# A change to a kernel

A Trainium2 kernel in raw Bass. Each change is traced through the code before it is run; then its result is given, and at the end why.

## The inputs

The reference program's inputs, by name, type and shape:

~~~text
x: float32 [3125, 128]
src: int32 [100000]
dst: int32 [100000]
L0_gnn_Wl0: float32 [128, 256]
L0_gnn_bl0: float32 [256]
L0_gnn_Wr0: float32 [128, 256]
L0_gnn_Wl1: float32 [256, 128]
L0_gnn_bl1: float32 [128]
L0_gnn_Wr1: float32 [256, 128]
L0_gnn_scale0: float32 []
L0_gnn_scale1: float32 []
L1_gnn_in_W: float32 [128, 128]
L1_gnn_in_b: float32 [128]
L1_gnn_dn_W: float32 [3, 128, 128]
L1_gnn_dn_b: float32 [3, 128]
L1_gnn_dn_g: float32 [3, 128]
L1_gnn_dn_beta: float32 [3, 128]
L1_gnn_pool_w: float32 [3, 128]
L1_gnn_bot_W: float32 [128, 128]
L1_gnn_bot_b: float32 [128]
L1_gnn_up_W: float32 [3, 256, 128]
L1_gnn_up_b: float32 [3, 128]
L1_gnn_up_g: float32 [3, 128]
L1_gnn_up_beta: float32 [3, 128]
L1_gnn_out_W: float32 [128, 128]
L1_gnn_out_b: float32 [128]
~~~

## The kernel

This version passes the check below. Parts that the changes do not touch are left out, as marked.

~~~python
from contextlib import ExitStack
import concourse.bass as bass
from concourse import mybir
ALU = mybir.AluOpType
ACT = mybir.ActivationFunctionType
AX = mybir.AxisListType
F32 = mybir.dt.float32
F16 = mybir.dt.float16
BF16 = mybir.dt.bfloat16
FP8 = mybir.dt.float8e4
I32 = mybir.dt.int32
U32 = mybir.dt.uint32
P = 128
NODES, FEAT, EDGES = 3125, 128, 100000
TILES = -(-NODES // P)
TAIL = NODES - (TILES - 1) * P
PAD = TILES * P
BLOCKS = 7
BLOCK = 448
COLS = BLOCKS * BLOCK
assert NODES <= COLS <= PAD
WIN = 8
# ... lines 23 to 35 left out
BATCH_PAIRS = BATCH // 2
# ... lines 37 to 40 left out
BLOCK_BATCHES = BLOCK // (BATCH * WIN)
FIRST_SUMS = 4
# ... lines 43 to 45 left out
CHECK_LAG = 4
FITS = 7
EP, EC = 125, 800
DMA = 16
# ... lines 50 to 65 left out
PACKINGS = 2
LEVEL_TILES = tuple(-(-n // P) for n in LAYOUT_NODES)
PITCH = (PAD,) + tuple(n + P for n in LAYOUT_NODES[1:])
COL_BLOCKS = (tuple((b * BLOCK, BLOCK) for b in range(BLOCKS)), ((0, 391), (391, 391), (782, 390), (1172, 390))) + (((0, 391), (391, 390)),) * 2
PASSES = (((0, 4), (4, 6), (6, BLOCKS)), ((0, 2), (2, 3), (3, 4)), ((0, 1), (1, 2)), ((0, 1), (1, 2)))
X_PARTS = ((4 * P, HALF, NODES), (3 * P, 8 * P, LEVEL_NODES[1]), (2 * P, LEVEL_NODES[2]))
MOST_DEGREE_ROOT = 20.0
assert MOST_DEGREE_ROOT ** 2 > SLOTS + 1
# ... lines 74 to 79 stand in the diff
    return [(t, min(3, tiles - t)) for t in range(0, tiles, 3)]
def gather_groups(level):
    return fours(LEVEL_TILES[level + 1])
def store_groups(level):
    return {13: [(0, 5), (5, 4), (9, 4)], 7: [(0, 4), (4, 3)]}[LEVEL_TILES[level + 1]]
def half_units(level):
    units = []
    for g, (m0, n) in enumerate(store_groups(level)):
# ... lines 88 to 99 left out
def before(counts, i):
    return sum(counts[:i])
# ... lines 102 to 111 left out
WHOLE_STEPS = (4096, 256, 16, 1)
INDEX_STEPS = WHOLE_STEPS[1:]
def score_keys(level):
    return [(2 * level + half, WHOLE_STEPS) for half in range(2)]
def tie_keys(level):
    return [k for lv in range(level - 1, -1, -1) for k in score_keys(lv)] + [(6, INDEX_STEPS)]
def gnn_kernel(nc, a, out):
    with ExitStack() as ctx:
        def sb(name, shape, dt):
            return ctx.enter_context(nc.sbuf_tensor(name, shape, dt))
        def sem(name):
            return ctx.enter_context(nc.semaphore(name))
        def dram(name, shape, dt):
            return nc.dram_tensor(name, shape, dt, kind="Internal").ap()
        edges = dram("edges", (EDGES,), I32)
        edge_table = dram("edge_table", (ROWS, SLOTS), I32)
        dk_dram = dram("dk_dram", (4, 2 * TILES, P), F32)
# ... lines 129 to 135 stand in the diff
        region1, region2 = region12[:, 0:6400], region12[:, 6400:12800]
        region34 = sb("region34", [P, 12800], F32)
        parts, region3 = region34[:, 0:6400], region34[:, 6400:12800]
# ... lines 139 to 151 left out
        slot_parts = sb("slot_parts", [P, 2, TILES], I32)
# ... lines 153 to 156 left out
        node_of = sb("node_of", [P, 3, LEVEL_TILES[1]], U32)
        d_up = sb("d_up", [P, PACKINGS, LEVEL_TILES[1]], F32)
# ... lines 159 to 172 left out
        keys = sb("keys", [P, 7, TILES], F32)
# ... lines 174 to 179 left out
        block_stats = keys[:, 0:2, :].rearrange("p k t -> p (k t)")[:, 0:6 * BLOCKS].rearrange("p (b k) -> p b k", k=6)
        flag = sb("flag", [P, 1], I32)
        tie = sb("tie", [P, 1], I32)
# ... lines 183 to 185 left out
        words = adj[:, :].bitcast(F32)
        gen_cols = words[:, 0:COLS]
        gen_hot = words[:, 3200:3200 + COLS // 2].bitcast(BF16)
        gen_rows = words[:, 4800:5056].bitcast(F16)
        gen_kept = words[:, 5100:8300].bitcast(F16).rearrange("p (t c) -> p t c", t=TILES)
        gen_degrees = words[:, 8300:8300 + PAD]
        gen_src = words[:, 11500:11501].bitcast(I32)
        gen_spare = words[:, 11504:11505]
        gen_all_src, gen_all_dst = (words[:, 12000 + EC * k:12000 + EC * (k + 1)].bitcast(I32) for k in range(2))
        gen_dst_f = words[:, 11502:11503]
        gen_nodes = words[:, 11510:11510 + TILES]
# ... lines 197 to 220 left out
        new_squares = region3[:, 5008:5008 + 3 * BLOCK].rearrange("p (r n) -> p r n", r=3)
# ... lines 222 to 230 left out
        dst_in, src_in, packed = (region1[0:EP, EC * k:EC * (k + 1)].bitcast(I32) for k in range(3))
        last_window, last_f = region1[0:EP, 3456:3456 + LASTS].bitcast(I32), region1[0:EP, 3488:3488 + LASTS]
# ... lines 233 to 235 left out
        edge_rows = region2[:, 3200:3200 + GROUPS * SLOTS].bitcast(I32).rearrange("p (g s) -> p g s", g=GROUPS)
# ... lines 237 to 245 left out
        adj_words = adj[:, :].bitcast(U32).rearrange("p (t n) -> p t n", t=TILES)
        def r34(at, words):
# ... lines 248 to 262 stand in the diff
        level_agg = {("in", 0): agg_t, ("dn", 0): agg_t, ("dn", 1): r34(1664, 1562), ("dn", 2): r34(3100, 781), ("bot", 3): r34(2100, 781),
                     ("up", 2): r34(3100, 781), ("up", 1): r34(1664, 1562), ("up", 0): r34(1664, COLS), ("out", 0): agg_t}
        level_squares = {("dn", 0): squares, ("dn", 1): r34(3354, 1562), ("dn", 2): r34(3881, 781),
                         ("up", 2): r34(3881, 781), ("up", 1): r34(3354, 1562), ("up", 0): r34(4800, COLS)}
        level_parts = [r34(at, n * P).bitcast(F16).rearrange("p (t k f) -> p t k f", t=n, k=2) for at, n in zip((0, 0, 0, 1100), LEVEL_TILES)]
        level_d = [d_all, r34(6618, 1562), r34(6618, 781), r34(6618, 781)]
        level_diag = [None] + [r34(at, n * P).rearrange("p (t n) -> p t n", t=n) for at, n in ((8180, 13), (7400, 7), (7400, 7))]
        up_diag = r34(11100, 13 * P).rearrange("p (t n) -> p t n", t=13)
# ... lines 271 to 277 stand in the diff
        abs_in = r34(11200, P).rearrange("p (s f) -> p s f", s=1)
        abs_up = r34(11200, 2 * P).rearrange("p (s f) -> p s f", s=2)
        psum = ctx.enter_context(nc.psum_tensor("psum", [P, 8, 512], F32))
# ... lines 281 to 348 left out
        totals_in = sem("totals_in")
        totals_out = sem("totals_out")
        hw_ready = sem("hw_ready")
        hw_kept = sem("hw_kept")
        hi_ready = sem("hi_ready")
        lo_ready = sem("lo_ready")
# ... lines 355 to 361 stand in the diff
        final_ready = sem("final_ready")
        final_turned = sem("final_turned")
        w2_ready = sem("w2_ready")
        stored = sem("stored")
        more_consts = sem("more_consts")
        adj_stored = sem("adj_stored")
        node_rows_out = sem("node_rows_out")
        keys_ready = sem("keys_ready")
        nodes_stored = sem("nodes_stored")
        tile_counted = sem("tile_counted")
        counts_out = sem("counts_out")
        ranks_ready = sem("ranks_ready")
        picks_ready = sem("picks_ready")
# ... lines 375 to 380 stand in the diff
        dve_turn_done = sem("dve_turn_done")
        act_turned = sem("act_turned")
        dve_turned = sem("dve_turned")
# ... lines 384 to 421 left out
        C_TILES = [LEVEL_TILES[c[1] + (c[0] == "up" and c[1] < PACKINGS)] for c in CONVS]
# ... lines 423 to 425 left out
        X_ENDS = [tuple(COL_BLOCKS[0][b1 - 1][0] + BLOCK for _, b1 in PASSES[0]) if c[0] == "in" else () if c[0] == "out"
# ... lines 427 to 430 left out
        ups = [i for i, c in enumerate(CONVS) if c[0] == "up" and c[1] < PACKINGS]
        ACT_TURNS, DVE_TURNS = ([turn_counts(lv)[e][1] for lv in range(PACKINGS)] for e in range(2))
# ... lines 433 to 435 left out
        SKIP_GROUPS = [len((threes if lv == 0 else fours)(LEVEL_TILES[lv])) for lv in range(PACKINGS)]
# ... lines 437 to 443 left out
        SRC_GATHERS = [[n for _, n in store_groups(lv)] + [0] * 3 for lv in range(PACKINGS)]
        ROW_GATHERS = [[len(range(2 * g, min(2 * g + 2, LEVEL_TILES[lv + 1]))) for g in range(7)] for lv in range(PACKINGS)]
        HALF_STORES = [[len(half_parts(lv)) * ((len(store_groups(lv)) + 1 - k) // 2) for k in range(2)] for lv in range(PACKINGS)]
        def x_arrived(i, t):
            return before(C_X, i) + 1 + sum(end <= t * P for end in X_ENDS[i][:-1])
        def src_arrived(level, g):
            return DMA * sum(SRC_GATHERS[lv][g] for lv in range(level + 1))
        def rows_arrived(turn, g):
            return DMA * sum(ROW_GATHERS[k][g] for k in range(turn + 1))
        def half_saved(level, g):
            return DMA * (before([h[g % 2] for h in HALF_STORES], level) + len(half_parts(level)) * (g // 2 + 1))
        def src_block(level, m):
            at, words = gathered_src[level]
            return region12[:, at + m * words:at + (m + 1) * words]
        def dst_block(level, n):
# ... lines 459 to 465 stand in the diff
            return LEVEL_TILES[level] * 2 * (b1 - b0)
        def half_rows(level, g):
            words = store_groups(level)[g][1] * P // 4
            return r34(half_at[level][g % 2], LEVEL_TILES[level] * words).rearrange("p (d w) -> p d w", w=words)
        def turn_unit(level, u):
# ... lines 471 to 473 left out
            if u < len(halves):
                g, d0, count, at, n = halves[u]
                to = half_rows(level, g).bitcast(FP8)[:, d0:d0 + count, at * P:(at + n) * P]
                return e, k, bank, to, psum[:, bank, 0:count * n * P].rearrange("p (d n) -> p d n", d=count)
            n, g = full_units(level)[u - len(halves)]
            m0, count = gather_groups(level)[g]
            to = packed_adj[level + 1][:, m0:m0 + count, n * P:(n + 1) * P]
            return e, k, bank, to, psum[:, bank, 0:count * P].rearrange("p (d n) -> p d n", d=count)
# ... lines 482 to 499 left out
        def _(sp):
# ... lines 501 to 514 left out
            def store_tiles(t0, t1):
                sp.dma_start(out[t0 * P:t1 * P, :].rearrange("(t p) f -> p t f", p=P),
                             nodebuf[:, t0 * P:t1 * P].rearrange("p (t f) -> p t f", f=FEAT)).then_inc(stored, DMA)
# ... lines 518 to 525 stand in the diff
                sp.dma_start(dk_dram[0], dk_rows).then_inc(dk_out, DMA)
                sp.wait_ge(dk_out, DMA)
                row = dk_dram[0].rearrange("(v t) p -> v (t p)", v=2)
                sp.wait_ge(proj_done, 2 * TILES)
                sp.wait_ge(blocks_out, BLOCKS * FIRST_UNIT)
                sp.dma_start(d_all, row[0:1, 0:COLS].broadcast_to((P, COLS))).then_inc(db_in, DMA)
# ... lines 532 to 538 stand in the diff
                            last = max(u for u, unit in enumerate(units) if unit[0] == g and unit[1] < d1) + 1
                            sp.wait_ge(act_turned, before(ACT_TURNS, lv) + (last + 1) // 2)
                            sp.wait_ge(dve_turned, before(DVE_TURNS, lv) + last // 2)
                            sp.dma_start(half_table[lv].rearrange("(d p) w -> p d w", p=P)[:, d0:d1, m0 * P // 4:(m0 + n) * P // 4],
                                         half_rows(lv, g).bitcast(I32)[:, d0:d1, :]).then_inc(half_stored[g % 2], DMA)
                    if lv < PACKINGS - 1:
                        sp.wait_ge(act_turned, before(ACT_TURNS, lv + 1))
                        sp.wait_ge(dve_turned, before(DVE_TURNS, lv + 1))
                        sp.dma_start(adj_table[lv + 1].rearrange("(t p) w -> p t w", p=P), packed_adj[lv + 1].bitcast(I32)).then_inc(adj_stored, DMA)
# ... lines 548 to 588 left out
        def _(pool):
# ... lines 590 to 604 left out
            for n, step in enumerate(WHOLE_STEPS):
                pool.iota(steps_iota[:, n, :], pattern=[[step, FAN]], base=-sum(WHOLE_STEPS[:n]), channel_multiplier=0,
                          allow_small_or_imprecise_dtypes=True).then_inc(consts_ready, 1)
            pool.iota(keys[:, 6, :], pattern=[[-P, TILES]], base=4095, channel_multiplier=-1,
# ... lines 609 to 627 left out
            with pool.If(general < 1):
                def gather(to, table, rows, signal):
                    pool.indirect_dma_start(out=to, out_offset=None, in_=table,
                                            in_offset=bass.IndirectOffsetOnAxis(ap=rows, axis=0)).then_inc(signal, DMA)
                pool.wait_ge(node_rows_out, L_RAW[0])
# ... lines 633 to 645 stand in the diff
                        gather(dst_block(lv, n).bitcast(I32), half_table[lv], node_of[:, lv, n:n + 1], rows_gathered[n // 2])
                for t, signal in enumerate(UP_SIGNALS):
                    if t == 0:
# ... lines 649 to 653 left out
                    gather(up_block(0, t).bitcast(I32), adj_table[0], node_of[:, 0, t:t + 1], up_gathered[signal])
# ... lines 655 to 708 left out
        def _(dve):
            steps = [0]
            def step(ins):
                ins.then_inc(dve_step, 1)
                steps[0] += 1
                dve.wait_ge(dve_step, steps[0])
            def rsqrt(to, of, half):
                v = nc.vector
                step(v.tensor_scalar(half.bitcast(I32), of.bitcast(I32), 1, None, ALU.logical_shift_right))
                step(v.tensor_scalar(to.bitcast(I32), half.bitcast(I32), -1.0, RSQRT_MAGIC, ALU.mult, ALU.add))
                for _ in range(3):
                    step(v.tensor_tensor(half, to, to, ALU.mult))
                    step(v.scalar_tensor_tensor(half, half, -0.5, of, ALU.mult, ALU.mult))
                    step(v.scalar_tensor_tensor(to, half, 1.5, to, ALU.add, ALU.mult))
# ... lines 723 to 728 left out
            def layernorm(src, to, junk, n):
# ... lines 730 to 738 left out
                return nc.vector.scalar_tensor_tensor(tiles(to), tiles(src), 0.0, per_node(inv), ALU.max, ALU.mult)
            def fit_powers(c0, c1, psum_cols):
# ... lines 741 to 743 left out
                step(nc.vector.tensor_scalar(bits.bitcast(I32), bits.bitcast(I32), 0x7F800000, None, ALU.bitwise_and))
                step(nc.vector.tensor_scalar(f.bitcast(I32), bits.bitcast(I32), -1.0, float(268 << 23), ALU.mult, ALU.add))
                step(nc.vector.tensor_scalar(u.bitcast(I32), f.bitcast(I32), -1.0, float(254 + 3 << 23), ALU.mult, ALU.add))
# ... lines 747 to 786 left out
            def edge_keys(g):
                dve.wait_ge(gathered[g], DMA)
                low, high, dest = (work[k].bitcast(I32) for k in range(3))
# ... lines 790 to 838 left out
            def general_degrees(level):
# ... lines 840 to 843 left out
                for b in range(BLOCKS):
                    nc.vector.tensor_copy(gen_degrees[:, b * BLOCK:(b + 1) * BLOCK], psum[:, b, 0:BLOCK]).then_inc(gen_degrees_back, 1)
# ... lines 846 to 865 left out
            def first_agg(to):
                return lambda b: nc.vector.tensor_scalar(to[:, b * BLOCK:(b + 1) * BLOCK], psum[:, b, 0:BLOCK],
                                                         1.0 / (UNIT_SCALE * COUNT), None, ALU.mult)
            def project(layer, width, bias, factor, to):
                for t in range(TILES):
# ... lines 871 to 874 left out
                    nc.vector.scalar_tensor_tensor(to[:, t, :], psum[:, t % 4, 0:width], factor[:, t:t + 1], tmp,
# ... lines 876 to 894 left out
            step(nc.vector.tensor_scalar(magnitude.bitcast(I32), vecs[:].bitcast(I32), 0x7FFFFFFF, None, ALU.bitwise_and))
# ... lines 896 to 904 left out
            nc.vector.tensor_scalar(abs_w.bitcast(I32), weights[:].bitcast(I32), 0x7FFFFFFF, None, ALU.bitwise_and).then_inc(abs_ready, 1)
# ... lines 906 to 930 left out
            def tanh(to, x, p, x2):
# ... lines 932 to 938 left out
                step(v.tensor_scalar(to, x2, TANH_Q[0], None, ALU.mult))
                for c in TANH_Q[1:-1]:
                    step(v.scalar_tensor_tensor(to, to, c, x2, ALU.add, ALU.mult))
                step(v.tensor_scalar(to, to, TANH_Q[-1], None, ALU.add))
                step(v.reciprocal(x2, to))
                step(v.tensor_tensor(to, p, x2, ALU.mult))
                step(v.tensor_scalar(to, to, BELOW_1, -BELOW_1, ALU.min, ALU.max))
                step(v.tensor_scalar(p, x, TANH_CLAMP, 1.0 - BELOW_1, ALU.is_ge, ALU.mult))
                step(v.tensor_tensor(to, to, p, ALU.add))
                step(v.tensor_scalar(p, x, -TANH_CLAMP, 1.0 - BELOW_1, ALU.is_le, ALU.mult))
                step(v.tensor_tensor(to, to, p, ALU.subtract))
            def second_layer(norm1):
# ... lines 951 to 953 left out
                for b0, b1 in ((0, 4), (4, BLOCKS)):
                    blocks_of(2, b0, b1, first_agg(agg1t[:, 1, :]))
                    for b in range(b0, b1):
                        dve.wait_ge(sq_ready, 2 * BLOCKS + b + 1)
                        block = agg_squares[:, b * BLOCK:(b + 1) * BLOCK]
# ... lines 959 to 1004 left out
            def first_layer():
# ... lines 1006 to 1016 left out
                step(v.tensor_copy(total, psum[:, 7, BLOCK:BLOCK + TILES]))
# ... lines 1018 to 1053 left out
            def layers(by_edges):
# ... lines 1055 to 1115 left out
                def choose(level):
# ... lines 1117 to 1123 left out
                    sign, bits = p.bitcast(I32), th.bitcast(I32)
# ... lines 1125 to 1127 left out
                    step(v.tensor_scalar(keys[:, 2 * level, :], sign, 32769.0, None, ALU.add))
                    step(v.tensor_scalar(sign, bits, 0xFFFF, None, ALU.bitwise_and))
                    step(v.tensor_scalar(keys[:, 2 * level + 1, :], sign, 1.0, None, ALU.add))
# ... lines 1131 to 1135 left out
                    def narrow(which, steps, step, total):
                        step(v.tensor_tensor(key, keys[:, which, :], equal, ALU.mult))
                        skipped = len(WHOLE_STEPS) - len(steps)
                        step(v.memset(base, 1.0 + sum(WHOLE_STEPS[:skipped])))
                        for n, size in enumerate(steps):
                            step(v.scalar_tensor_tensor(
                                compare_buf, key.rearrange("p (o t) -> p o t", o=1).broadcast_to((P, FAN, TILES)), base,
                                steps_iota[:, skipped + n, :].rearrange("p (j o) -> p j o", o=1).broadcast_to((P, FAN, TILES)),
                                ALU.subtract, ALU.is_ge))
                            total(v.tensor_reduce(search[:, 16:16 + FAN], compare_buf, AX.X, ALU.add))
                            step(v.tensor_scalar(search[:, 48:48 + FAN], psum[:, 7, 0:FAN], need, 0.0, ALU.is_ge, ALU.add, accum_out=count))
                            step(v.scalar_tensor_tensor(base, count, float(size), base, ALU.mult, ALU.add))
                        step(v.tensor_scalar(base, base, -float(sum(WHOLE_STEPS)), None, ALU.add))
                        step(v.tensor_scalar(above, key, base, 0.0, ALU.is_gt, ALU.add, accum_out=search[:, 16:17]))
                        total(v.tensor_scalar(equal, key, base, 0.0, ALU.is_equal, ALU.add, accum_out=search[:, 17:18]))
                        step(v.tensor_tensor(chosen, chosen, above, ALU.add))
                        step(v.tensor_tensor(need, need, psum[:, 7, 0:1], ALU.subtract))
# ... lines 1153 to 1156 left out
                    for which, steps in score_keys(level):
                        narrow(which, steps, step, total)
# ... lines 1159 to 1161 left out
                    with dve.If(tied > 0):
                        tie_counts = [0, 0]
                        def tie_link(ins):
# ... lines 1165 to 1167 left out
                        def tie_total(ins):
# ... lines 1169 to 1171 left out
                        for which, steps in tie_keys(level):
                            narrow(which, steps, tie_link, tie_total)
# ... lines 1174 to 1177 left out
                for i, (kind, level, slot, slots, norm) in enumerate(CONVS):
# ... lines 1179 to 1182 left out
                    if i in UNSCALED:
                        step(v.tensor_reduce(bounds[:, slot:slot + 1], nodes_t, AX.X, ALU.max, apply_absolute_value=True))
                        v.tensor_scalar(abs_w.bitcast(I32), weights[:].bitcast(I32), 0x7FFFFFFF, None, ALU.bitwise_and).then_inc(abs_ready, 1)
# ... lines 1186 to 1205 left out
                    blocks_of(unit, 0, BLOCKS, lambda b: v.scalar_tensor_tensor(
                        agg_t[:, b * BLOCK:(b + 1) * BLOCK], psum[:, b, 0:BLOCK], unfit[:, i:i + 1], d_all[:, b * BLOCK:(b + 1) * BLOCK],
# ... lines 1208 to 1221 left out
                    else:
# ... lines 1223 to 1227 left out
                        for c0, c1 in halves(level):
                            if level == 0:
                                v.tensor_scalar(agg_t[:, c0:c1], agg_t[:, c0:c1], minus_mean, None, ALU.add).then_inc(v_centered, 1)
                            else:
                                v.scalar_tensor_tensor(agg_t[:, c0:c1], agg_t[:, c0:c1], minus_mean, kept[:, c0:c1],
                                                       ALU.add, ALU.mult).then_inc(v_centered, 1)
                        normed = sum(c[4] is not None for c in CONVS[:i]) + 1
# ... lines 1235 to 1239 left out
                        for h, (c0, c1) in enumerate(halves(level)):
                            dve.wait_ge(relu_done, 2 * normed - 1 + h)
# ... lines 1242 to 1255 left out
            def unet():
# ... lines 1257 to 1266 left out
                def turn(level):
                    for u in range(1, turns(level), 2):
                        e, k, bank, to, source = turn_unit(level, u)
# ... lines 1270 to 1275 left out
                        v.tensor_copy(to, source, saturate=False).then_inc(dve_turned, 1)
                def pick(level):
# ... lines 1278 to 1280 left out
                    at = search_at[level]
                    compare = r34(at, FAN * tiles_here).rearrange("p (j t) -> p j t", j=FAN)
                    at += FAN * tiles_here
                    equal, key, above, chosen = (r34(at + k * tiles_here, tiles_here) for k in range(4))
# ... lines 1285 to 1290 left out
                    else:
                        dve.wait_ge(node_rows_out, before(L_RAW, level + 1))
                        step(v.tensor_scalar(x, node_rows[level][:, :, P], pool_norm[:, level:level + 1], None, ALU.mult))
                    tanh(th, x, p, x2)
                    step(v.tensor_scalar(th, th, 0.0, None, ALU.add))
                    sign, bits = p.bitcast(I32), th.bitcast(I32)
                    key_hi, key_lo = (node_rows[level][:, :, P + k] for k in range(2))
# ... lines 1298 to 1302 left out
                    step(v.tensor_scalar(key_lo, sign, 1.0, None, ALU.add))
                    if level == 0:
                        v.tensor_copy(node_rows[0][:, :, P + 3], dcol[:, 0, 0, :])
# ... lines 1306 to 1312 stand in the diff
                    step(v.tensor_copy(equal, kept))
                    step(v.memset(chosen, 0.0))
                    step(v.memset(need, float(LEVEL_NODES[level + 1])))
                    def narrow(source, steps, step, total):
                        step(v.tensor_tensor(key, source, equal, ALU.mult))
                        skipped = len(WHOLE_STEPS) - len(steps)
                        step(v.memset(base, 1.0 + sum(WHOLE_STEPS[:skipped])))
                        for n, size in enumerate(steps):
                            step(v.scalar_tensor_tensor(
                                compare, key.rearrange("p (o t) -> p o t", o=1).broadcast_to((P, FAN, tiles_here)), base,
                                steps_iota[:, skipped + n, :].rearrange("p (j o) -> p j o", o=1).broadcast_to((P, FAN, tiles_here)),
                                ALU.subtract, ALU.is_ge))
                            total(v.tensor_reduce(search[:, 16:16 + FAN], compare, AX.X, ALU.add))
                            step(v.tensor_scalar(search[:, 48:48 + FAN], psum[:, 7, 0:FAN], need, 0.0, ALU.is_ge, ALU.add, accum_out=count))
                            step(v.scalar_tensor_tensor(base, count, float(size), base, ALU.mult, ALU.add))
                        step(v.tensor_scalar(base, base, -float(sum(WHOLE_STEPS)), None, ALU.add))
                        step(v.tensor_scalar(above, key, base, 0.0, ALU.is_gt, ALU.add, accum_out=search[:, 16:17]))
                        total(v.tensor_scalar(equal, key, base, 0.0, ALU.is_equal, ALU.add, accum_out=search[:, 17:18]))
                        step(v.tensor_tensor(chosen, chosen, above, ALU.add))
                        step(v.tensor_tensor(need, need, psum[:, 7, 0:1], ALU.subtract))
# ... lines 1333 to 1342 left out
                    narrow(key_hi, WHOLE_STEPS, step, total)
                    narrow(key_lo, WHOLE_STEPS, step, total)
# ... lines 1345 to 1347 left out
                    with dve.If(tied > 0):
                        tie_counts = [0, 0]
                        def tie_link(ins):
# ... lines 1351 to 1353 left out
                        def tie_total(ins):
                            ins.then_inc(tie_in[level], 1)
                            tie_counts[1] += 1
                            dve.wait_ge(tie_out[level], tie_counts[1])
# ... lines 1358 to 1364 stand in the diff
                    v.tensor_copy(kept16[:, 0:tiles_here], chosen).then_inc(kept_ready, 1)
                    dve.wait_ge(kept_ready, level + 2)
                    if level == PACKINGS:
# ... lines 1368 to 1378 left out
                    picks = r34(picks_at[level], pairs * P).bitcast(BF16).rearrange("p (t n i) -> p t n i", n=P, i=2)
# ... lines 1380 to 1391 left out
                    v.tensor_tensor(node_of[:, level, 0:packed_tiles], above_tiles, psum[:, 6, packed_tiles:2 * packed_tiles], ALU.add
# ... lines 1393 to 1400 left out
                for lv in range(1, PACKINGS + 1):
# ... lines 1402 to 1416 left out
                def fit_first():
                    v.tensor_scalar(abs_in.bitcast(I32), weights[:, in_slot:in_slot + 1, :].bitcast(I32), 0x7FFFFFFF, None, ALU.bitwise_and
# ... lines 1419 to 1423 left out
                for i, (kind, level, slot, slots, norm) in enumerate(CONVS):
                    n_tiles = LEVEL_TILES[level]
                    x, agg = level_x[level], level_agg[kind, level]
                    d_row = late_d if kind in ("up", "out") and level == 0 else level_d[level]
                    if i in POOLED:
                        pick(level - 1)
                        if level <= PACKINGS:
                            turn(level - 1)
                        packed_degrees(level)
                    if i == 5:
                        step(v.tensor_reduce(bounds[:, slot:slot + 1], level_x[3][:, 0:LAYOUT_NODES[3]], AX.X, ALU.max, apply_absolute_value=True))
                        v.tensor_scalar(abs_up.bitcast(I32), weights[:, slot:slot + 2, :].bitcast(I32), 0x7FFFFFFF, None, ALU.bitwise_and).then_inc(abs_ready, 1)
# ... lines 1436 to 1439 left out
                    d_src = d_up[:, level, :] if i in ups else dcol[:, level, 0, :]
                    for t in range(n_src):
                        bank = 4 + t // 4 % 4
                        dve.wait_ge(hi_ready, before(C_TILES, i) + (t + 1 if i in POOLED else min(t - t % 4 + 4, n_src)))
                        source = packed_rows[level][:, t, 0:P] if i in POOLED else psum[:, bank, (t % 4) * P:(t % 4 + 1) * P]
# ... lines 1445 to 1451 stand in the diff
                        v.tensor_tensor(diag, ident[:].rearrange("p (o n) -> p o n", o=1).broadcast_to((P, n_tiles, P)), d_col,
                                        ALU.mult).then_inc(d_diag_ready, 1)
                        if i == 3:
# ... lines 1455 to 1523 left out
        def _(act):
# ... lines 1525 to 1566 left out
            adj_dests = adj[:, :].rearrange("p (t n) -> p t n", t=TILES)
# ... lines 1568 to 1574 left out
            def first_sums(b):
                act.wait_ge(sums0_done, b + 1)
                nc.scalar.activation(agg0t[:, b * BLOCK:(b + 1) * BLOCK], psum[:, 6 + b % 2, 0:BLOCK], ACT.Copy,
                                     scale=1.0 / (UNIT_SCALE * COUNT)).then_inc(sums0_out, 1)
            def sum_squares(b):
                c0, c1 = b * BLOCK, (b + 1) * BLOCK if b < BLOCKS - 1 else PAD
                act.wait_ge(sums0_out, b + 1)
                nc.scalar.activation(squares[:, c0:c1], agg0t[:, c0:c1], ACT.Square).then_inc(sq_ready, 1)
            for q in range(PAIRS):
# ... lines 1584 to 1587 left out
                b, at = divmod(q - 2 * BATCH_PAIRS * BLOCK_BATCHES - FIRST_SUMS, BATCH_PAIRS * BLOCK_BATCHES)
                if b >= 0 and at == 0:
                    first_sums(b)
                if b >= 0 and at == 1:
                    sum_squares(b)
                n, at = divmod(q + 1 - 2 * BATCH_PAIRS - CHECK_LAG, 2 * BATCH_PAIRS)
                if n >= 0 and at == 0:
# ... lines 1595 to 1665 left out
            with act.If(general < 1):
# ... lines 1667 to 1670 left out
                for b in range(2 * BLOCKS):
                    act.wait_ge(blocks_out, BLOCKS + b + 1)
                    m, c0 = b // BLOCKS, b % BLOCKS * BLOCK
                    if b >= BLOCKS + 3:
                        act.wait_ge(squares_added, b - BLOCKS - 2)
                    nc.scalar.activation(agg_squares[:, c0:c0 + BLOCK] if m == 0 else new_squares[:, b % BLOCKS % 3, :], agg1t[:, m, c0:c0 + BLOCK],
# ... lines 1677 to 1704 left out
                copy = lambda to, source, **k: nc.scalar.activation(to, source, ACT.Copy, **k)
# ... lines 1706 to 1715 left out
                def take_skip(p):
                    level, b0, b1, bank = SKIP_PASSES[p]
                    to = skip_stage if p < 2 else skip_total[level]
                    act.wait_ge(skip_summed, p + 1)
                    for b in range(b0, b1):
                        c0, width = COL_BLOCKS[level][b]
                        copy(to[:, c0:c0 + width], psum[:, bank + b - b0, 0:width], scale=unfit[:, SKIP_CONV[level]:SKIP_CONV[level] + 1]).then_inc(skip_out, 1)
                    if p == 2:
                        copy(skip_total[0][:, 0:4 * BLOCK], skip_stage).then_inc(skip_out, 1)
                normed = 0
                for i, (kind, level, slot, slots, norm) in enumerate(CONVS):
                    n_tiles = LEVEL_TILES[level]
                    x, agg = level_x[level], level_agg[kind, level]
                    if i in POOLED:
# ... lines 1730 to 1733 left out
                        for g, (t0, n) in enumerate((fours if below == 0 else threes)(LEVEL_TILES[below])):
                            act.wait_ge(hw_kept, before(L_RAW, below) + g + 1)
                            if below == 0:
                                copy(node_rows[0][:, t0:t0 + n, 0:P], psum[:, 3 + g % RAW_RING, 0:n * P].rearrange("p (t f) -> p t f", f=P)
                                     ).then_inc(node_rows_out, 1)
                            else:
                                copy(node_rows[below][:, t0:t0 + n, 0:P + 1], scored_group(below, g, n)).then_inc(node_rows_out, 1)
                        take_skip((0, 2, 3)[below])
                        for u in range(0, turns(below) if below < PACKINGS else 0, 2):
                            e, k, bank, to, source = turn_unit(below, u)
# ... lines 1744 to 1748 left out
                            if u < len(half_units(below)) and half_units(below)[u][0] >= 2:
                                g = half_units(below)[u][0]
                                act.wait_ge(half_stored[g % 2], half_saved(below, g - 2))
# ... lines 1752 to 1758 stand in the diff
                    d_src = d_up[:, level, :] if i in ups else dcol[:, level, 0, :]
                    for t in range(C_TILES[i]):
                        if i in POOLED:
                            source = packed_rows[level][:, t, 0:P]
# ... lines 1763 to 1776 left out
            with act.Else():
# ... lines 1778 to 1781 left out
                for i, (kind, level, slot, slots, norm) in enumerate(CONVS):
# ... lines 1783 to 1795 left out
                    if norm is not None:
                        normed += 1
                        for h, (c0, c1) in enumerate(halves(level)):
                            act.wait_ge(v_centered, 2 * normed - 1 + h)
# ... lines 1800 to 1804 left out
                        for h, (c0, c1) in enumerate(halves(level)):
                            nc.scalar.activation(nodes_t[:, c0:c1], agg_t[:, c0:c1], ACT.Relu, bias=vecs[:, beta:beta + 1],
                                                 scale=bn[:, 3:4]).then_inc(relu_done, 1)
# ... lines 1808 to 1817 left out
        def _(pe):
# ... lines 1819 to 1846 left out
            def first_sums(b, n0, n1):
# ... lines 1848 to 1851 left out
                for n in range(n0, n1):
                    t, k = n // 2, n % 2
                    last = pe.matmul(psum[:, 6 + b % 2, 0:BLOCK], parts0[:, t, k, :],
                                     adj[:, t * PAD + b * BLOCK:t * PAD + (b + 1) * BLOCK], start=(n == 0), stop=(n == 2 * TILES - 1))
                if n1 == 2 * TILES:
                    last.then_inc(sums0_done, 1)
            def sum_norms(t0, t1):
                pe.wait_ge(sq_ready, min(BLOCKS, -(-t1 * P // BLOCK)))
                for t in range(t0, t1):
                    last = pe.matmul(psum[:, 7, BLOCK + t:BLOCK + t + 1], squares[:, t * P:(t + 1) * P], ones[:, 0:1], start=True, stop=True)
# ... lines 1862 to 1866 left out
            for q in range(PAIRS):
# ... lines 1868 to 1872 left out
                for i in range(2):
# ... lines 1874 to 1877 left out
                    t, at = divmod(WIN * (2 * q + i), P)
                    loops = psum[:, q % BUILD_BANKS, i * KEYS:(i + 1) * KEYS].rearrange("p (j t) -> p j t", t=TILES)[:, :, t]
                    last = pe.matmul(loops, ident16[:], ident16[:, at:at + WIN], start=False, stop=True)
                last.then_inc(pair_done, 1)
                b, at = divmod(q - block_pairs - FIRST_SUMS, block_pairs)
                if b >= 0 and at < TILES:
                    first_sums(b, SUMS_PER_PAIR * at, SUMS_PER_PAIR * (at + 1))
                    sums = b * 2 * TILES + SUMS_PER_PAIR * (at + 1)
# ... lines 1886 to 1893 left out
            def general_sum(n, weight, rows):
                first = n * GEN_STEPS
                def products(lhs, k_rows, begin, end):
                    for k in range(len(lhs)):
                        for b in range(BLOCKS):
                            last = pe.matmul(psum[:, b, 0:BLOCK], lhs[k], gen_hot[0:k_rows, b * BLOCK:(b + 1) * BLOCK],
# ... lines 1900 to 1924 left out
            def fast_aggregate(unit, weight, ready, first, products=None, between=None):
                for half, (b0, b1) in enumerate(((0, 4), (4, BLOCKS))):
# ... lines 1927 to 1930 left out
                    for t in range(TILES):
# ... lines 1932 to 1935 left out
                        for k in range(2):
                            for b in range(b0, b1):
                                last = pe.matmul(psum[:, b, 0:BLOCK], weight(t, k),
                                                 adj[:, t * PAD + b * BLOCK:t * PAD + (b + 1) * BLOCK],
# ... lines 1940 to 1959 left out
            def degree_sums(level, by_edges):
# ... lines 1961 to 1975 left out
                else:
                    for d in range(TILES):
                        for t in range(TILES):
                            last = pe.matmul(psum[:, 7, d:d + 1], adj[:, t * PAD + d * P:t * PAD + (d + 1) * P], kept16[:, t:t + 1],
# ... lines 1980 to 2067 left out
            def layers(by_edges):
# ... lines 2069 to 2113 left out
                for i, (kind, level, slot, slots, norm) in enumerate(CONVS):
# ... lines 2115 to 2118 left out
                    else:
                        pe.wait_ge(xt_half, sum(c[4] is not None for c in CONVS[:i]))
# ... lines 2121 to 2159 left out
                    pe.wait_ge(weights_fit, len(CONVS) - len(UNSCALED) + sum(u <= i for u in UNSCALED))
# ... lines 2161 to 2204 left out
            def skip_sums(p, n0, n1):
                level, b0, b1, bank = SKIP_PASSES[p]
                blocks = b1 - b0
                for n in range(n0, n1):
# ... lines 2209 to 2213 left out
                    rows = adj[:, t * PAD + c0:t * PAD + c0 + width] if level == 0 else packed_adj[1][:, t, c0:c0 + width]
# ... lines 2215 to 2220 left out
            def pack(level, below, b_tiles, n_tiles, groups):
# ... lines 2222 to 2232 left out
                picks = r34(picks_at[below], -(-b_tiles // 2) * P).bitcast(BF16).rearrange("p (t n i) -> p t n i", n=P, i=2)
                for t in range(b_tiles):
                    last = pe.matmul(psum[:, 6, 0:2 * n_tiles].rearrange("p (k m) -> p k m", k=2), picks[:, t // 2, :, t % 2], found[:, t, :, 0:n_tiles],
# ... lines 2236 to 2243 left out
                def sum_degrees(n):
# ... lines 2245 to 2251 left out
                    for m in range(n_tiles):
                        last = pe.matmul(psum[:, 6, 64 + n:65 + n], packed_adj[level][:, m, n * P:(n + 1) * P],
                                         ones_col[:] if m < n_tiles - 1 else last_real[:, below:level],
                                         start=(m == 0), stop=(m == n_tiles - 1))
                    return last
                for u in range(turns(below)):
# ... lines 2258 to 2268 left out
                    if u < len(halves):
                        g, d0, count, m_at, n = halves[u]
                        m0 = store_groups(below)[g][0] + m_at
                        pe.wait_ge(src_gathered[g], src_arrived(below, g))
                        for d in range(d0, d0 + count):
                            for m in range(m0, m0 + n):
                                at = ((d - d0) * n + m - m0) * P
                                last = pe.matmul(psum[:, bank, at:at + P], src_block(below, m).bitcast(FP8)[:, d * P:(d + 1) * P], ident_h[:],
# ... lines 2277 to 2287 left out
                sum_degrees(n_tiles - 2)
                sum_degrees(n_tiles - 1).then_inc(packed_deg, 1)
# ... lines 2290 to 2298 left out
            def spin(count):
                for n in range(count):
                    pe.matmul(psum[:, 7, 32:32 + BLOCK], ident_h[:], adj[:, 0:BLOCK], start=True, stop=True)
            def unet():
# ... lines 2303 to 2305 left out
                for i, (kind, level, slot, slots, norm) in enumerate(CONVS):
                    n_tiles, here = LEVEL_TILES[level], level_parts[level]
                    groups = fours(n_tiles)
# ... lines 2309 to 2317 left out
                    if i in POOLED:
# ... lines 2319 to 2354 left out
                        if below == PACKINGS:
                            pe.wait_ge(skip_out, SKIP_OUT[3])
                            pe.wait_ge(node_rows_out, before(L_RAW, level))
                            for d in range(n_tiles):
                                for t in range(n_tiles):
                                    last = pe.matmul(psum[:, 6, 64 + d:65 + d], packed_adj[level][:, t, d * P:(d + 1) * P], kept16[:, t:t + 1],
                                                     start=(t == 0), stop=(t == n_tiles - 1))
                            last.then_inc(packed_deg, 1)
                        else:
                            pack(level, below, b_tiles, n_tiles, groups)
# ... lines 2365 to 2375 left out
                    def products(g):
# ... lines 2377 to 2381 left out
                        for t in range(t0, t0 + n):
                            at = psum[:, 4 + g % 4, (t - t0) * P:(t - t0 + 1) * P]
                            if kind == "up" and i not in ups:
                                pe.wait_ge(xt_ready, whole)
                                pe.matmul(at, level_x[level][:, t * P:(t + 1) * P], weights[:, slot + 1, :], start=True, stop=False)
                                last = pe.matmul(at, level_x[level + 1][:, t * P:(t + 1) * P], weights[:, slot, :], start=False, stop=True)
# ... lines 2388 to 2456 left out
~~~

## The check

Each version is built for the chip and then run in the instruction-level simulator with its race detector on. The run must end, and the outputs must be finite and agree with the reference within bounds. A version can fail by a data race, a semaphore race, a deadlock, NaN or inf, wrong values, a read of memory that it has not written, or a refusal by the build. The simulator fills memory that was never written with NaN and refuses most reads of bytes that still belong to an earlier tile.

## Change 1, to the kernel above

~~~diff
--- before.py
+++ after.py
@@ -74,6 +74,8 @@
 TURN_BANKS = 3
 ROW = (PAD, 13 * P, 7 * P, 4 * P)
 NODE_ROW = (P + 4, P + 6, P + 6)
+BOTH_ROW = 944
+assert BOTH_ROW >= PAD // 4 + NODE_ROW[0]
 def fours(tiles):
     return [(t, min(4, tiles - t)) for t in range(0, tiles, 4)]
 def threes(tiles):
@@ -129,7 +131,8 @@
         xs_dram = dram("xs_dram", (3, P, PAD), F32)
         adj_table = [dram(f"adj_table{lv}", (LEVEL_TILES[lv] * P, ROW[lv] // 4), I32) for lv in range(PACKINGS)]
         half_table = [dram(f"half_table{lv}", (LEVEL_TILES[lv] * P, ROW[lv + 1] // 4), I32) for lv in range(PACKINGS)]
-        node_table = [dram(f"node_table{lv}", (LEVEL_TILES[lv] * P, NODE_ROW[lv]), F32) for lv in range(PACKINGS)]
+        both_table = dram("both_table", (LEVEL_TILES[0] * P, BOTH_ROW), F32)
+        node_table = [None] + [dram(f"node_table{lv}", (LEVEL_TILES[lv] * P, NODE_ROW[lv]), F32) for lv in range(1, PACKINGS)]
         gen_table = {n: dram(f"gen_table{n}", (PAD, n), F16) for n in (256, 512)}
         adj = sb("adj", [P, TILES * PAD], FP8)
         region12 = sb("region12", [P, 12800], F32)
@@ -248,15 +251,17 @@
             return region34[:, at:at + words]
         def fp8_rows(at, words):
             return region12[:, at:at + words].bitcast(FP8)
-        gathered_src = [(0, 800), (0, 416), (0, 224)]
+        gathered_src = [(0, BOTH_ROW), (0, 416), (0, 224)]
         gathered_dst = [(0, 416), (2912, 224), (896, 128)]
         packed_adj = [None] + [fp8_rows(at, LEVEL_TILES[lv] * ROW[lv] // 4).rearrange("p (t n) -> p t n", n=ROW[lv])
                                for lv, at in ((1, 5408), (2, 10816))]
         packed_adj.append(packed_adj[2])
-        half_at = ((3828, 7828), (6618, 8282), (6618, 7514))
+        half_at = ((3808, 7808), (6618, 8282), (6618, 7514))
         node_rows = [r34(0, LEVEL_TILES[lv] * NODE_ROW[lv]).rearrange("p (t f) -> p t f", f=NODE_ROW[lv]) for lv in range(3)]
         packed_rows = [None] + [r34(at, LEVEL_TILES[lv] * NODE_ROW[lv - 1]).rearrange("p (t f) -> p t f", f=NODE_ROW[lv - 1])
-                                for lv, at in ((1, 11028), (2, 2100))] + [node_rows[2]]
+                                for lv, at in ((1, 1664), (2, 2100))] + [node_rows[2]]
+        gathered_rows = region12[:, 0:LEVEL_TILES[1] * BOTH_ROW].rearrange("p (t w) -> p t w", w=BOTH_ROW)[:, :, PAD // 4:PAD // 4 + NODE_ROW[0]]
+        packed_keys = keys[:, 2:6, 0:LEVEL_TILES[1]].rearrange("p k t -> p t k")
         search_at = (3328, 1768, 952)
         picks_at = (11028, 3100, 1100)
         level_x = [nodes_t, r34(4928, PITCH[1]), r34(8300, PITCH[2]), r34(3100, PITCH[3])]
@@ -271,7 +276,7 @@
         late_d = r34(9664, COLS)
         skip_raw = r34(9530, 13 * P)
         skip_parts = [ap.bitcast(F16).rearrange("p (t k f) -> p t k f", t=n, k=2) for ap, n in ((nodebuf[:], TILES), (r34(4928, 13 * P), 13))]
-        skip_stage = region12[:, 10816:10816 + 4 * BLOCK]
+        skip_stage = r34(11008, 4 * BLOCK)
         skip_total = [nodebuf[:, 0:COLS], r34(9530, LAYOUT_NODES[1])]
         up_block_at = ((2912, 3712, 4512, 10816, 11616, 0, 800, 1600, 5408, 6208, 7008, 7808, 8608), tuple(416 * m for m in range(7)))
         out_bias = r34(4800, P)
@@ -355,7 +360,6 @@
         v_centered = sem("v_centered")
         v_squared = sem("v_squared")
         coef_ready = sem("coef_ready")
-        relu_done = sem("relu_done")
         xs_out = sem("xs_out")
         weights_fit = sem("weights_fit")
         xs_in = sem("xs_in")
@@ -375,6 +379,7 @@
         nodes_found = sem("nodes_found")
         nodes_known = sem("nodes_known")
         nodes_gathered = sem("nodes_gathered")
+        rows_moved = relu_done = sem("rows_moved_or_relu_done")
         rows_gathered = [sem(f"rows_gathered{n}") for n in range(len(SUMS))]
         src_gathered, up_gathered = rows_gathered[7:10], rows_gathered[10:16]
         act_turn_done = sem("act_turn_done")
@@ -459,7 +464,7 @@
             at, words = gathered_dst[level]
             return region12[:, at + n * words:at + (n + 1) * words]
         def up_block(level, t):
-            at, words = up_block_at[level][t], gathered_src[level][1]
+            at, words = up_block_at[level][t], ROW[level] // 4
             return region12[:, at:at + words]
         def skip_sizes(p):
             level, b0, b1, bank = SKIP_PASSES[p]
@@ -518,8 +523,10 @@
             def store_tail():
                 sp.dma_start(out[whole:NODES, :], nodebuf[0:TAIL, whole:PAD]).then_inc(stored, DMA)
             with sp.If(general < 1):
-                sp.dma_start(adj_table[0].rearrange("(t p) w -> p t w", p=P),
-                             adj[:, :].bitcast(I32).rearrange("p (t w) -> p t w", t=TILES)).then_inc(adj_stored, DMA)
+                adj_rows = adj[:, :].bitcast(I32).rearrange("p (t w) -> p t w", t=TILES)
+                both_rows = both_table.rearrange("(t p) w -> p t w", p=P)
+                sp.dma_start(both_rows[:, :, 0:PAD // 4].bitcast(I32), adj_rows).then_inc(adj_stored, DMA)
+                sp.dma_start(adj_table[0].rearrange("(t p) w -> p t w", p=P), adj_rows).then_inc(adj_stored, DMA)
                 sp.wait_ge(centered, 3)
                 sp.dma_start(xs_dram[0], nodebuf[:]).then_inc(xs_out, DMA)
                 sp.wait_ge(dkrows_ready, 1)
@@ -532,7 +539,8 @@
                 for lv in range(PACKINGS):
                     sp.wait_ge(node_rows_out, before(L_RAW, lv + 1))
                     sp.wait_ge(keys_ready, lv + 1)
-                    sp.dma_start(node_table[lv].rearrange("(t p) f -> p t f", p=P), node_rows[lv]).then_inc(nodes_stored, DMA)
+                    to = both_rows[:, :, PAD // 4:PAD // 4 + NODE_ROW[0]] if lv == 0 else node_table[lv].rearrange("(t p) f -> p t f", p=P)
+                    sp.dma_start(to, node_rows[lv]).then_inc(nodes_stored, DMA)
                     units = half_units(lv)
                     for g, (m0, n) in enumerate(store_groups(lv)):
                         for d0, d1 in half_parts(lv):
@@ -633,13 +641,25 @@
                 for lv in range(PACKINGS):
                     tiles_up = LEVEL_TILES[lv + 1]
                     pool.wait_ge(nodes_known, lv + 1)
-                    pool.wait_ge(adj_stored, DMA * (lv + 1))
+                    pool.wait_ge(adj_stored, DMA * (1 if lv == 0 else 3))
+                    if lv == 0:
+                        pool.wait_ge(nodes_stored, DMA)
                     for g, (m0, n) in enumerate(store_groups(lv)):
                         for m in range(m0, m0 + n):
-                            gather(src_block(lv, m).bitcast(I32), adj_table[lv], node_of[:, lv, m:m + 1], src_gathered[g])
-                    pool.wait_ge(nodes_stored, DMA * (lv + 1))
-                    for m in range(tiles_up):
-                        gather(packed_rows[lv + 1][:, m, :], node_table[lv], node_of[:, lv, m:m + 1], nodes_gathered)
+                            if lv == 0:
+                                gather(src_block(0, m), both_table, node_of[:, 0, m:m + 1], src_gathered[g])
+                            else:
+                                gather(src_block(lv, m).bitcast(I32), adj_table[lv], node_of[:, lv, m:m + 1], src_gathered[g])
+                    if lv == 0:
+                        for g in range(len(store_groups(0))):
+                            pool.wait_ge(src_gathered[g], src_arrived(0, g))
+                        pool.tensor_copy(packed_rows[1][:, :, 0:P], gathered_rows[:, :, 0:P]).then_inc(rows_moved, 1)
+                        pool.tensor_copy(packed_keys, gathered_rows[:, :, P:P + 4]).then_inc(rows_moved, 1)
+                        pool.wait_ge(rows_moved, 2)
+                    else:
+                        pool.wait_ge(nodes_stored, DMA * (lv + 1))
+                        for m in range(tiles_up):
+                            gather(packed_rows[lv + 1][:, m, :], node_table[lv], node_of[:, lv, m:m + 1], nodes_gathered)
                     for g in range(len(store_groups(lv))):
                         pool.wait_ge(half_stored[g % 2], half_saved(lv, g))
                     for n in range(tiles_up):
@@ -1306,7 +1326,7 @@
                         v.tensor_copy(node_rows[0][:, :, P + 2], keys[:, 6, :]).then_inc(keys_ready, 1)
                     elif level == 1:
                         v.tensor_copy(node_rows[1][:, :, P + 5], dcol[:, 1, 0, 0:tiles_here])
-                        v.tensor_copy(node_rows[1][:, :, P + 2:P + 5], packed_rows[1][:, :, P:P + 3]).then_inc(keys_ready, 1)
+                        v.tensor_copy(node_rows[1][:, :, P + 2:P + 5], packed_keys[:, :, 0:3]).then_inc(keys_ready, 1)
                     else:
                         dve.sem_inc(keys_ready, 1)
                     base, need, count = search[:, 0:1], search[:, 1:2], search[:, 2:3]
@@ -1358,7 +1378,7 @@
                         if level == 0:
                             narrow(keys[:, 6, :], INDEX_STEPS, tie_link, tie_total)
                         for column in range((0, 3, 5)[level]):
-                            narrow(packed_rows[level][:, :, P + column], INDEX_STEPS if column == (0, 2, 4)[level] else WHOLE_STEPS, tie_link, tie_total)
+                            narrow(packed_keys[:, :, column] if level == 1 else packed_rows[level][:, :, P + column], INDEX_STEPS if column == (0, 2, 4)[level] else WHOLE_STEPS, tie_link, tie_total)
                     step(v.tensor_tensor(chosen, chosen, equal, ALU.add))
                     if level == PACKINGS:
                         step(v.tensor_copy(dcol[:, level + 1, 1, 0:tiles_here], chosen))
@@ -1445,7 +1465,7 @@
                         v.scalar_tensor_tensor(level_parts[level][:, t, 1, :], source, d_src[:, t:t + 1], level_parts[level][:, t, 0, :],
                                                ALU.mult, ALU.subtract).then_inc(lo_ready, 1)
                     if i in POOLED and level <= PACKINGS:
-                        step(v.tensor_copy(d_up[:, level - 1, 0:n_tiles], packed_rows[level][:, :, P + (3 if level == 1 else 5)]))
+                        step(v.tensor_copy(d_up[:, level - 1, 0:n_tiles], packed_keys[:, :, 3] if level == 1 else packed_rows[level][:, :, P + 5]))
                     if level > 0:
                         d_col = dcol[:, level, 0, 0:n_tiles].rearrange("p (t o) -> p t o", o=1).broadcast_to((P, n_tiles, P))
                         diag = up_diag if kind == "up" and level == 1 else level_diag[level]
@@ -1752,7 +1772,7 @@
                             act.wait_ge(act_turn_done, k + 1)
                             copy(to, source, saturate=False).then_inc(act_turned, 1)
                         if below < PACKINGS:
-                            act.wait_ge(nodes_gathered, DMA * sum(LEVEL_TILES[1:level + 1]))
+                            act.wait_ge(*((rows_moved, 2) if level == 1 else (nodes_gathered, DMA * LEVEL_TILES[2])))
                         else:
                             act.wait_ge(node_rows_out, before(L_RAW, level))
                         act.wait_ge(packed_d, level)
~~~

### Trace

1. The diff in order.
   - BOTH_ROW = 944 with an assert.
   - `both_table` replaces `node_table[0]`; `node_table` keeps only level 1.
   - `gathered_src[0]` has a stride of 944 words.
   - `half_at[0]` moves from (3828, 7828) to (3808, 7808).
   - `packed_rows[1]` moves from r34 word 11028 to 1664.
   - New views `gathered_rows` (region12) and `packed_keys` (keys 2:6).
   - `skip_stage` moves from region12 word 10816 to r34 word 11008.
   - `rows_moved` and `relu_done` become one semaphore.
   - `up_block` takes its width from ROW.
   - SP writes the adjacency to DRAM twice, both on `adj_stored`; node rows of level 0 go into `both_table`.
   - Pool waits for `adj_stored` at 16 or 48, gathers combined rows, then makes two tensor copies.
   - DVE reads `packed_keys`; ACT waits on `rows_moved`.

2. Sizes. PAD is 3200, so PAD // 4 = 800 and NODE_ROW[0] = 132; 932 <= 944. Thirteen blocks of 944 end at 12272, inside 12800. `both_table` is [3200, 944] and each gather destination is 944 F32 words wide, so shapes agree. `up_block` keeps 3200 // 4 = 800 words for level 0 and 416 for level 1, as before.

3. Do words 932..943 of each row matter? No printed line writes them, so the gather carries fill into region12. `gathered_rows` stops at 932, and the PE reads the block as FP8 only through `d * P:(d + 1) * P` with d up to 24, i.e. words below 800. The fill is carried but never computed on.

4. region12 lifetimes at level 0. Src blocks now reach 12272, which overlaps the old `skip_stage` (10816..12608) and explains its move. Level 0 destination blocks are 13 * 416 = 5408 words and `packed_adj[1]` is 5408..10816. Could they overwrite node rows not yet moved? Pool executes `pool.wait_ge(rows_moved, 2)` before the half-table gathers, and the full units need those gathers. Closed for both.

5. r34 lifetimes. The search ends at 3328 + 16 * 25 + 4 * 25 = 3828, so the new half start of 3808 lies in `chosen` (3803..3828). Half rows are written only after PE products of gathered blocks, which need `nodes_known`; by then `kept16` has been copied from `chosen` and `node_of` formed. The halves are 25 * 160 = 4000 words (3808..7808) and 25 * 128 = 3200 words (7808..11008), adjoining `skip_stage` exactly.

6. `packed_rows[1]` is 1664..3380 and overlaps `node_rows[0]` (0..3300). Pool now waits `nodes_stored` >= DMA before the gathers, and the copy comes later, so the store has read its source. `level_parts[1]` ends at 1664. The level 1 aggregate at 1664 is formed after the parts have been made from these rows.

7. `skip_stage` is now 11008..12800. `picks_at[0]` is 11028 with 13 * 128 = 1664 words, to 12692. Does ACT's `take_skip(0)` come before DVE writes picks, or before the PE has read them? It waits only for `skip_summed`, and the PE lines that place pass 0 are left out. `skip_raw` (9530..11194) also overlaps by 186 words, with its writer left out. Both stay open as risks.

8. Pool copies. Both operands are in SBUF, so GpSimd may access them. Each copy stays within its partitions. The sources were awaited through all three `src_gathered` semaphores at 5, 4 and 4 DMAs (80, 64, 64), each the full total. ACT waits `rows_moved` >= 2. DVE's first read of `packed_keys`, for `d_up`, follows its `hi_ready` waits, which need ACT's work after that wait. Ordered.

9. `relu_done` appears in the printed lines only under `act.Else()` and DVE's `layers`, while `rows_moved` is under `pool.If(general < 1)`. The branches exclude each other, so the alias mixes no increments in one run as far as printed.

10. `adj_stored`. SP issues two DMAs with no wait between them:
    `sp.dma_start(both_rows[:, :, 0:PAD // 4].bitcast(I32), adj_rows).then_inc(adj_stored, DMA)`
    `sp.dma_start(adj_table[0]..., adj_rows).then_inc(adj_stored, DMA)`.
    Pool then runs `pool.wait_ge(adj_stored, DMA * (1 if lv == 0 else 3))`, so it waits for 16 at level 0. The total from the two is 32. Can the second DMA's increments meet the 16? Each engine posts its own +1. With eight from each DMA the count is 16 while half of the first is outstanding. The Trainium skill's DMA page says completion is not FIFO per issuing engine, and that two DMAs in flight sharing one semaphore let an intermediate wait pass early.

11. Does something else order the first DMA before Pool's gather? `nodes_stored` >= 16 comes from a later DMA on SP, and Pool waits for it only after its `adj_stored` wait. SP's printed waits (`centered`, `dkrows_ready`, `dk_out`, `proj_done`, `blocks_out`, `node_rows_out`, `keys_ready`, `act_turned`, `dve_turned`) name no `adj_stored`. Nor is there a printed wait between the two issues.

12. Was this present before? The old code had one level 0 DMA on `adj_stored`. The next came after `act_turned` and `dve_turned` of level 0, downstream of Pool's first wait. So 16 had a single source; the change destroys that. The wait for 48 at level 1 is for all three and is sound, and it also protects the later `adj_table[0]` gathers.

13. Ranking. The unordered pair on `adj_stored` with a wait at half the total is present on every run of the fast path and fully printed. In practice the bytes probably land long before, so values may be right, but the race detector should object to the wait itself. The `skip_stage` and picks overlap could give a data race, but rests on unseen order. No deadlock appears: 48 is reached by three DMAs. The forecast is a semaphore race at Pool's level 0 wait.

Verdict before the run: it fails with a semaphore race (chance of passing: 27 in 100).

### Result

The version produced NaN or inf.

~~~text
NonfiniteError: both_table has 1536 nan elements, 1.2711864406779663% of the runs that the gather moves
~~~

## Trying a fix

The message counts 1536 NaN elements in `both_table`. One gather moves one row per partition: 128 rows of 944 words, 120832 in all, and 1536 / 120832 is the printed 1.27118...%. That is 12 words a row. SP writes words 0:800 and 800:932; `BOTH_ROW = 944` leaves 932:944 unwritten, yet `gather(src_block(0, m), both_table, ...)` moves whole rows. Never computing on the fill does not help, because the read itself is refused. The repair must make every gathered word a written one. Setting the pitch to 932 does so for table, gather and views together, whereas narrowing only the gather would part its width from the table's pitch. Separately, the wait at 16 of step 10 still spans two DMAs on one semaphore, so it is raised to 32.

~~~diff
--- before.py
+++ after.py
@@ -75,5 +75,5 @@
 ROW = (PAD, 13 * P, 7 * P, 4 * P)
 NODE_ROW = (P + 4, P + 6, P + 6)
-BOTH_ROW = 944
+BOTH_ROW = PAD // 4 + NODE_ROW[0]
 assert BOTH_ROW >= PAD // 4 + NODE_ROW[0]
 def fours(tiles):
@@ -642,5 +642,5 @@
                     tiles_up = LEVEL_TILES[lv + 1]
                     pool.wait_ge(nodes_known, lv + 1)
-                    pool.wait_ge(adj_stored, DMA * (1 if lv == 0 else 3))
+                    pool.wait_ge(adj_stored, DMA * (2 if lv == 0 else 3))
                     if lv == 0:
                         pool.wait_ge(nodes_stored, DMA)
~~~

Each row becomes 800 + 132 = 932 words, all stored before Pool gathers. Thirteen blocks end at 12116, inside `region12`, and every view follows `BOTH_ROW`. The wait for 32 counts both unconditional stores, so it cannot starve; the third store reaches 48 later. The remaining risk is `skip_stage` at 11008, which shares words with `picks_at[0]` and `skip_raw`. Their order rests on left-out lines and could now show as a data race. A pass is more likely than not. Chance of passing: 76 in 100.

The patched version passed the check.

The run confirms that rows of 932 written words pass the gather; the patched version was not run on a chip. The pitch cures the reported fault. No run tested the wait at 32 alone, so it is not proven that the check needed it. Pool's level 0 wait now also counts the store to `adj_table[0]`, which the gathers do not read. A separate semaphore for the first store, if one is free, would leave the store to `adj_table[0]` out of that wait.

## Why change 1 failed

The rule is that a gather of whole rows reads each word of the row, so each word must have been written, whether or not an engine later computes on it. That memory never written holds NaN comes from the stated fill rule; that a gather may not move it comes from the message.

Before the change the level 0 rows came from two tables without padding: `adj_table[0]`, 800 words wide, and `node_table[0]`, 132 words wide. SP's stores filled both widths entirely.

On a chip the padding looks harmless (not run): `gathered_rows` ends at word 932, and the PE's slices `d * P:(d + 1) * P` end at FP8 element 3200, which is word 800. Only the checker objects to this fault.

The trace in hindsight. Step 3 went wrong. It found the exact words, "no printed line writes them, so the gather carries fill into region12", then closed because nothing computes on them. It assumed without checking that a DMA may carry NaN if no engine reads it.

Steps 10 to 12 turn on `adj_stored`: increments of the two DMAs on different engines have no order, so a count of 16 can mix them while both are in flight. The Trainium skill's DMA page describes this hazard. Step 13 erred in ranking it first; the reported message does not mention it. In the patched version Pool waits for 32 at level 0, the full count of both stores, so no mixed count can release the gathers.

To carry over. When a change packs several stores into one padded DRAM row and gathers whole rows, compare the words written per row with the words the gather moves. In this simulator unwritten padding still fails at the gather, even if no instruction computes on it.
